# A change to a kernel

A Trainium2 kernel in raw Bass. Each change is traced through the code before it is run; then its result is given, and at the end why.

## The inputs

From the reference program:

~~~python
kernel_name = 'mk_flamingo_gated_d2_seqx_r8_b06e83'
~~~

The reference program's inputs, by name, type and shape:

~~~text
x: float32 [8, 256, 128]
ctx_1024: float32 [8, 512, 128]
g_xattn: float32 [2]
g_ffn: float32 [2]
L0_xattn_Wq: float32 [128, 128]
L0_xattn_bq: float32 [128]
L0_xattn_Wk: float32 [128, 128]
L0_xattn_bk: float32 [128]
L0_xattn_Wv: float32 [128, 128]
L0_xattn_bv: float32 [128]
L0_xattn_Wo: float32 [128, 128]
L0_xattn_bo: float32 [128]
L0_ffn_gate_w: float32 [8, 128]
L0_ffn_gate_b: float32 [8]
L0_ffn_w1: float32 [8, 512, 128]
L0_ffn_b1: float32 [8, 512]
L0_ffn_w2: float32 [8, 128, 512]
L0_ffn_b2: float32 [8, 128]
L1_xattn_sa_wq: float32 [128, 128]
L1_xattn_sa_bq: float32 [128]
L1_xattn_sa_wk: float32 [128, 128]
L1_xattn_sa_bk: float32 [128]
L1_xattn_sa_wv: float32 [128, 128]
L1_xattn_sa_bv: float32 [128]
L1_xattn_ln1_g: float32 [128]
L1_xattn_ln1_b: float32 [128]
L1_xattn_ca_wq: float32 [128, 128]
L1_xattn_ca_bq: float32 [128]
L1_xattn_ca_wk: float32 [128, 128]
L1_xattn_ca_bk: float32 [128]
L1_xattn_ca_wv: float32 [128, 128]
L1_xattn_ca_bv: float32 [128]
L1_xattn_ln2_g: float32 [128]
L1_xattn_ln2_b: float32 [128]
L1_xattn_fc1_w: float32 [128, 512]
L1_xattn_fc1_b: float32 [512]
L1_xattn_fc2_w: float32 [512, 128]
L1_xattn_fc2_b: float32 [128]
L1_xattn_ln3_g: float32 [128]
L1_xattn_ln3_b: float32 [128]
L1_ffn_g1: float32 [128]
L1_ffn_g2: float32 [128]
L1_ffn_wq: float32 [128, 128]
L1_ffn_wk: float32 [128, 32]
L1_ffn_wv: float32 [128, 32]
L1_ffn_wo: float32 [128, 128]
L1_ffn_gate: float32 [128, 4]
L1_ffn_w1: float32 [4, 128, 384]
L1_ffn_w2: float32 [4, 384, 128]
L1_ffn_w3: float32 [4, 128, 384]
~~~

## The kernel

This version passes the check below. Parts that the changes do not touch are left out, as marked.

~~~python
from contextlib import ExitStack
import numpy as np
import concourse.bass as bass
import concourse.mybir as mybir
from concourse.alu_op_type import AluOpType as ALU
F32 = mybir.dt.float32
BF16 = mybir.dt.bfloat16
ACT = mybir.ActivationFunctionType
AX = mybir.AxisListType
P = 128
D = 128
B = 8
SQ = 256
QT = SQ // P
SC = 512
HEADS = 16
HD = D // HEADS
PARTS = 3
ROWS = PARTS * PARTS * HD
MROW = ROWS
KROWS = MROW + PARTS
GH = 4
# ... lines 23 to 29 stand in the diff
HALF = B // 2
GT = HALF * QT
TILE = 256
NT = HALF * SQ // TILE + E0 - 1
WRING = 4
WCOLS = 2 * H0 + H0 // P + D
E1, H1 = 4, 384
T1 = H1 // P
HF = 512
BLK = 512
NBLK = B * SQ // BLK
BT = BLK // P
EPS = 1e-5
EPS_RMS = 1.1920928955078125e-07
class Att:
    def __init__(self, name, keys, own_kv, rope, wo, tail):
        self.name, self.keys, self.own_kv, self.rope, self.wo, self.tail = name, keys, own_kv, rope, wo, tail
        self.kt = keys // P
        self.slots = HEADS * self.kt * SQ // 1024
        self.hps = HEADS // self.slots
        self.gs = self.slots // NG
        self.lead = 2 * self.gs + 1
        self.avs = self.kt // 2
    def units(self, s):
        return 1 if self.rope and s % self.gs else 2
# ... lines 55 to 62 left out
def att(n):
    return ATTS[n // B]
def run_of(n):
    return next((lo, hi) for lo, hi in RUNS if lo <= n < hi)
MISC_KINDS = ("xT", "q", "k", "v", "maxT", "ctx", "aT", "proj", "nT", "f.back", "f.nT", "m0.gate", "m0.rank",
              "m0.xT", "m0.down", "m1.gate", "m1.down")
E_KINDS = ("E", "m0.h", "f.h", "m1.h")
def post_items(n):
    a = att(n)
# ... lines 72 to 83 left out
def s_units(n, s, u):
    out = [("S", n, (s, u))]
    a = att(n)
    gs = a.gs
    if u == a.units(s) - 1 and s % gs == gs - 1:
        out.append(("maxsplit", n, s // gs))
    return out
def s_plan(lo, hi):
    plan = {(n, s): [] for n in range(lo, hi) for s in range(att(n).slots)}
    plan[None] = []
    for n in range(lo, hi):
        a = att(n)
        for t in range(a.slots):
# ... lines 97 to 101 left out
            else:
                p = att(n - 1)
# ... lines 104 to 157 left out
        last = HALF * g + HALF - 1
        n = last + 1
        for p, kind in ((11, "m0.gate"), (12, "m0.choose"), (13, "m0.rank")):
# ... lines 161 to 219 left out
def body(n, plan):
# ... lines 221 to 249 left out
        for p, st in post_items(n - 1).items():
# ... lines 251 to 267 left out
    for s in range(a.slots):
        ahead = [(m, t, u) for m, t in plan[(n, s)] for u in range(att(m).units(t))]
        units = [s_units(*x) for x in ahead]
        if s >= a.gs:
            units += [[("AV", n, (s // a.gs - 1, x))] for x in range(a.avs) if (x + 1) * a.gs // a.avs - 1 == s % a.gs]
        elif n > lo:
            p = att(n - 1)
            units += [[("AV", n - 1, (NG - 1, x))] for x in range(p.avs) if (x + 1) * a.gs // p.avs - 1 == s]
# ... lines 276 to 283 left out
        out.append(("E", n, s))
# ... lines 285 to 290 left out
    last, gaps = len(units) - 1, max(1, len(rest) - 1)
# ... lines 292 to 298 left out
def project(n):
    steps = [("q", n, None), ("qsplit", n, None), ("k", n, None), ("ksplit", n, 0)]
    if att(n).kt > 2:
        steps.append(("ksplit", n, 1))
    return steps
def start_steps(plan):
# ... lines 305 to 309 left out
    for k, (n, s) in enumerate(plan[None]):
        for u in range(2):
            out += s_units(n, s, u)
        if k == att(0).gs:
            out += [("maxT", 0, 0), ("qstore", 1, None), ("kstore", 1, None), ("loadin", 2, None)]
    return out + [("xstat", 2, None)]
def moe1_steps():
    n, last = N - 1, NBLK - 1
    post = [st for p, sts in sorted(post_items(n).items()) for st in sts]
    out = [("loadres", n, None)] + [("AV", n, (NG - 1, p)) for p in range(att(n).avs)]
    steps = E1 * T1 + 1
    extra = {k: [st] for k, st in zip((0, 1, 2, 4, 6, 7), post)}
    extra[7].append(("m1.xload", last, None))
    extra[steps] = [("m1.gate", last, None), ("m1.choose", last, 0)]
    for k in range(1, 5):
        extra[steps + k] = [("m1.choose", last, k)]
    for i in range(NBLK):
        for k in range(steps):
            out += expert_steps(i, k) + expert_down(i, k) + extra.get(i * steps + k, [])
        out.append(("m1.store", i, None))
        if i + 2 < NBLK:
            out.append(("m1.load", i + 2, None))
# ... lines 332 to 341 left out
def count(kinds, last=lambda st: True):
    at = {}
    for st in STEPS:
        if st[0] in kinds and last(st):
            at[st] = len(at)
    return at
# ... lines 348 to 353 stand in the diff
def slot(n, s):
    return SLOT[("E", n, s)]
# ... lines 356 to 362 stand in the diff
        if st[0] == "E":
            g = st[2] // att(st[1]).gs
            user[c] = ("av", group(st[1], g) + 1)
        elif st[0] == "f.h":
            user[c] = ("av", GROUP[("f.down", st[1], None)] + 1)
        else:
            user[c] = ("misc", MISC[("m1.down", st[1], st[2][0])] + 1)
    return user
RING_AT = count(("E", "f.h", "m1.h"))
# ... lines 372 to 374 left out
def in_count(n):
    return sum(IN_PER[att(m).name] for m in range(n % 2, n + 1, 2))
def out_count(n):
    return sum(OUT_PER[att(m).name] for m in range(n % 2, n + 1, 2))
def program(nc, dram, outs):
    es = ExitStack()
    with es:
        def sb(name, shape, dt=F32):
            return es.enter_context(nc.sbuf_tensor(name, shape, dt))
        def sem(name):
            return es.enter_context(nc.semaphore(name))
# ... lines 386 to 391 left out
        xs_rows = [scratch(f"xs_rows{g}", (NT * TILE, D)) for g in range(B // HALF)]
        ys_rows = [scratch(f"ys_rows{g}", (NT * TILE, D)) for g in range(B // HALF)]
# ... lines 394 to 398 left out
        RES = {"att0": ("x", "x1"), "att1": ("z", "y1"), "att2": ("y1", "y2"), "att3": ("z4", "u")}
        NEXT = {"att1": "att2", "att2": "ffn", "att3": "moe1"}
        def batch_rows(name, b):
# ... lines 402 to 409 stand in the diff
        identb = sb("identb", [P, P], BF16)
        wts = sb("wts", [P, 16, D])
        WI = {n: i for i, n in enumerate(("att0_q", "att0_k", "att0_v", "att0_o", "att1_q", "att1_k", "att1_v",
# ... lines 413 to 427 left out
        zeros = sb("zeros", [P, QT, GH])
        zero8 = zeros[:, :, :]
        wbig = sb("wbig", [P, max(3 * E1 * H1 + 2 * HF, WRING * WCOLS + GT * D)])
        w_0 = wbig[:, 0:WRING * WCOLS].rearrange("p (r c) -> p r c", r=WRING)
        zg = wbig[:, WRING * WCOLS:WRING * WCOLS + GT * D].rearrange("p (t d) -> p t d", t=GT)
        w1_1 = wbig[:, 0:E1 * H1].rearrange("p (e h) -> p e h", e=E1)
        w3_1 = wbig[:, E1 * H1:2 * E1 * H1].rearrange("p (e h) -> p e h", e=E1)
        w2_1 = wbig[:, 2 * E1 * H1:3 * E1 * H1].rearrange("p (e t d) -> p e t d", e=E1, t=H1 // P)
        fc1 = wbig[:, 3 * E1 * H1:3 * E1 * H1 + HF]
# ... lines 437 to 440 left out
        fc1b = sb("fc1b", [P, HF // P])
# ... lines 442 to 446 left out
        Qst = sb("Qst", [P, 2, HEADS, SQ], BF16)
        Vx = sb("Vx", [P, 2, SC // P, HEADS, VW])
        prob = sb("prob", [P, RING, 1024])
# ... lines 450 to 460 left out
        nmax = sb("nmax", [P, 4, QT, GH])
        mres = sb("mres", [P, 2, QT * GH])
        mparts = sb("mparts", [P, 4, QT, PARTS, GH], BF16)
        mrow = sb("mrow", [PARTS * GH, 2, SQ], BF16)
# ... lines 465 to 477 left out
        FB = sb("FB", [P, 6, BLK])
# ... lines 479 to 481 left out
        xs_T = FB[:, 1, :].rearrange("p (a c) -> p a c", a=2)
# ... lines 483 to 485 left out
        f_x, f_res, f_res2, f_out = FB[:, 0, :], as_rows(FB[:, 1, :]), as_rows(FB[:, 4, :]), as_rows(FB[:, 5, :])
        m1_x = [FB[:, 0, :], FB[:, 5, :], qk[:, 0:BLK], qk[:, BLK:2 * BLK]]
# ... lines 488 to 497 left out
        m0_hid = sb("m0_hid", [P, 2, H0 // P * TILE])
# ... lines 499 to 535 left out
        s_drained = sem("s_drained")
        e_filled = sem("e_filled")
        e_drained = sem("e_drained")
# ... lines 539 to 560 left out
        m0_win = [sem(f"m0_win{k}") for k in range(WRING)]
# ... lines 562 to 572 left out
        m1_gated = sem("m1_gated")
# ... lines 574 to 590 left out
        def _(sp):
            def first(dst, src):
                sp.dma_start(dst, src).then_inc(first_loaded, 16)
            def late(dst, src):
                sp.dma_start(dst, src).then_inc(late_loaded, 16)
            def step(kind, n, arg):
# ... lines 597 to 606 left out
                elif kind == "m0.down":
                    wait_drained(sp, (kind, n, arg))
                    dst = ys_rows[n][arg * TILE:(arg + 1) * TILE, :].rearrange("(t p) d -> p t d", p=P)
                    sp.dma_start(dst, ys_out[:, arg % 2, :, :]).then_inc(m0_ystored[arg % 2], 16)
                elif kind == "f.load":
# ... lines 612 to 616 left out
                    sp.dma_start(f_x, feat["ffn"][:, n * BLK:(n + 1) * BLK]).then_inc(f_loaded, 16)
                    sp.dma_start(f_res, block_rows("y2", n)).then_inc(f_loaded, 16)
                    sp.dma_start(f_res2, block_rows("x2", n)).then_inc(f_loaded, 16)
                elif kind == "f.store":
# ... lines 621 to 626 left out
                    else:
                        wait_drained(sp, ("f.nT", n, None))
                        sp.dma_start(feat["att3"][:, n * BLK:(n + 1) * BLK], fT).then_inc(f_stored, 16)
                elif kind == "m1.xload":
# ... lines 631 to 637 left out
                    sp.dma_start(m1_x[n], feat["moe1"][:, n * BLK:(n + 1) * BLK]).then_inc(m1_xin[n], 16)
# ... lines 639 to 651 left out
            def att_step(kind, n, arg):
                a, par, b = att(n), n % 2, n % B
                if kind == "weights":
                    if arg == 0:
                        sp.wait_ge(misc_filled, MISC[("m0.down", B // HALF - 1, NT - 1)] + 1)
                        sp.dma_start(fc1[:, :], dram["fc1"]).then_inc(w1_loaded, 16)
                    elif arg == 1:
                        sp.dma_start(fc2[:, :, :], dram["fc2"]).then_inc(w1_loaded, 16)
                    else:
                        k = arg - 2
                        dst, src = ((w1_1, "w1_1"), (w3_1, "w3_1"), (w2_1, "w2_1"))[k // E1]
                        sp.dma_start(dst[:, k % E1], dram[src][:, k % E1]).then_inc(w1_loaded, 16)
# ... lines 664 to 687 left out
                elif kind == "qstore":
# ... lines 689 to 692 left out
                    dst = q_scr[par].rearrange("(t r) p c -> p t r c", r=PARTS)
                    for t in range(PARTS):
                        src = qp[:, t, :].unsqueeze(1).to_broadcast([P, PARTS, SQ])
                        sp.dma_start(dst[:, t, :, :], src).then_inc(q_stored[par], 16)
                elif kind == "kstore":
                    sp.wait_ge(k_split, n + 1)
                    dst = k_parts(par, a.keys).rearrange("(r t) p c -> p r t c", r=PARTS)
                    for r in range(PARTS):
                        sp.dma_start(dst[:, r, :, :], kp[:, :, 0:a.keys]).then_inc(k_stored[par], 16)
                elif kind == "loadqk":
                    if n >= 2:
# ... lines 704 to 706 left out
                        sp.wait_ge(e_filled, done)
# ... lines 708 to 710 left out
                    sp.dma_start(Qst[0:ROWS, par, hs, :], q_src[:, hs, :]).then_inc(qk_loaded[par][arg], 16)
# ... lines 712 to 723 left out
                elif kind == "nT":
# ... lines 725 to 729 left out
                    if a.name in NEXT:
                        dst = feat[NEXT[a.name]].rearrange("p (b c) -> b p c", c=SQ)
                        sp.dma_start(dst[b], nT[:, :]).then_inc(out_stored[par], 16)
# ... lines 733 to 754 left out
            for g in range(B // HALF):
                blank = dram["blank"].unsqueeze(0).to_broadcast([NT, TILE, D])
                sp.dma_start(xs_rows[g].rearrange("(n r) d -> n r d", r=TILE), blank).then_inc(blank_stored, 16)
# ... lines 758 to 762 left out
        def _(po):
# ... lines 764 to 793 left out
            def step(kind, n, arg):
# ... lines 795 to 799 left out
                elif kind == "ksplit":
# ... lines 801 to 804 left out
                    if arg == att(n).kt // 2 - 1:
# ... lines 806 to 808 left out
                elif kind == "maxsplit":
                    a, g = att(n), NG * n + arg
                    last_slot = (arg + 1) * a.gs - 1
                    po.wait_ge(max_split, g)
                    po.wait_ge(s_drained, UNIT[("S", n, (last_slot, a.units(last_slot) - 1))] + 1)
                    if g >= 4:
                        po.wait_ge(rows_landed[arg % 2], 16 * (g // 2) - 16)
                    src = nmax[:, arg, :, :]
                    r3 = mres[:, 0, :].rearrange("p (a b) -> p a b", a=QT)
                    dst = mparts[:, arg, :, :, :]
                    counted(po.tensor_tensor(dst[:, :, 0, :], src, zero8, ALU.add))
                    settled()
                    counted(po.tensor_tensor(r3, src, dst[:, :, 0, :], ALU.subtract))
                    settled()
                    counted(po.tensor_copy(dst[:, :, 1, :], r3))
                    settled()
                    po.tensor_tensor(dst[:, :, 2, :], r3, dst[:, :, 1, :], ALU.subtract).then_inc(max_split, 1)
# ... lines 826 to 829 left out
                elif kind in ("resid", "proj"):
                    po.wait_ge(rstd_ready, n)
                    po.wait_ge(stats_ready, n + 1)
                    rsqrt(LA, QT, att(n).tail == "rms").then_inc(rstd_ready, 1)
# ... lines 834 to 837 left out
                elif kind == "m0.wload":
                    po.wait_ge(m0_planned, 2 * n + 1)
                    if arg >= WRING:
                        wait_drained(po, ("m0.down", n, arg - WRING))
# ... lines 842 to 844 left out
                    po.indirect_dma_start(out=w_0[:, arg % WRING, :], out_offset=None, in_=dram["w_0"], in_offset=index) \
                        .then_inc(m0_win[arg % WRING], 16)
# ... lines 847 to 868 left out
        def _(act):
# ... lines 870 to 875 left out
            def prob_free(st):
                if RING_AT[st] >= RING:
                    which, need = USER[RING_AT[st] - RING]
                    act.wait_ge(av_filled if which == "av" else misc_filled, need)
# ... lines 880 to 893 stand in the diff
                elif kind == "xT":
                    act.wait_ge(misc_filled, MISC[st] + 1)
                    act.activation(inT[:, n % 2, :], misc[:, 0:SQ], ACT.Copy).then_inc(misc_drained, 1)
                elif kind == "q" and not att(n).rope:
# ... lines 898 to 900 left out
                    c = CI[att(n).name + "_q"]
                    act.activation(qf[:, :], misc[:, 0:SQ], ACT.Identity, bias=qbias[:, c:c + 1], scale=SCALE) \
                        .then_inc(q_ready, 1)
                    act.wait_ge(q_ready, n + 1)
                    act.sem_inc(misc_drained, 1)
                elif kind == "k" and not att(n).rope:
                    keys = att(n).keys
# ... lines 908 to 910 left out
                    c = CI[att(n).name + "_k"]
                    act.activation(kf[:, 0:keys], misc[:, 0:keys], ACT.Identity, bias=cols[:, c:c + 1]) \
                        .then_inc(k_ready, 1)
                    act.wait_ge(k_ready, n + 1)
                    act.sem_inc(misc_drained, 1)
                elif kind == "maxT":
# ... lines 917 to 920 left out
                    act.activation(mrow[:, arg % 2, :], misc[0:PARTS * GH, :].bitcast(BF16)[:, 0:SQ], ACT.Copy) \
# ... lines 922 to 932 left out
                elif kind == "m0.gate" and n == 0:
                    act.wait_ge(late_loaded, LATE)
                    act.activation(below[:, :], below_f, ACT.Copy).then_inc(below_made, 1)
# ... lines 936 to 962 stand in the diff
                        .then_inc(av_drained, 1)
                elif kind == "f.nT":
                    act.wait_ge(misc_filled, MISC[st] + 1)
                    if n:
                        act.wait_ge(f_stored, 48 * n)
                    act.activation(fT, misc[:, :], ACT.Copy).then_inc(misc_drained, 1)
                elif kind == "m1.choose" and arg == 0:
# ... lines 970 to 980 stand in the diff
        def _(ve):
            ve.memset(Vx[:, :, :, :, :], 0.0)
            ve.drain()
# ... lines 984 to 993 left out
            def apply_norm(L, dst, src, t, rms=False):
                mv, rstd = L["mv"], L["rstd"]
                for i in range(t):
                    if rms:
                        last = ve.tensor_scalar(dst[:, i, :], src[:, i, :], rstd[:, i:i + 1], None, ALU.mult)
                    else:
                        last = ve.tensor_scalar(dst[:, i, :], src[:, i, :], mv[:, i, 0:1], rstd[:, i:i + 1],
                                                ALU.subtract, ALU.mult)
# ... lines 1002 to 1006 left out
            def one_hot(dst, src, e, tiles):
# ... lines 1008 to 1010 left out
                ve.tensor_reduce(top, src, AX.X, ALU.max)
# ... lines 1012 to 1014 left out
                ve.tensor_tensor(eq, eq, io, ALU.mult)
                ve.drain()
                ve.tensor_reduce(low, eq, AX.X, ALU.min)
                ve.drain()
                ve.tensor_tensor(dst, low.unsqueeze(2).to_broadcast(bc), io, ALU.is_equal)
                ve.drain()
            def step(kind, n, arg):
# ... lines 1022 to 1025 left out
                elif kind[0:3] == "m1.":
# ... lines 1027 to 1029 left out
            def att_step(kind, n, arg):
                st, a, par = (kind, n, arg), att(n), n % 2
                if kind == "S":
                    s, u = arg
                    c, g = UNIT[st], s // a.gs
                    ve.wait_ge(s_filled, c + 1)
                    if s % a.gs == 0 and u == 0 and NG * n + g >= 4:
# ... lines 1037 to 1053 stand in the diff
                    if n >= B:
                        ve.wait_ge(y_back[par], 16 * QT * ((n - B) // 2 + 1))
                        ve.scalar_tensor_tensor(out=xr[:, par, :, :], in0=yg[:, par, :, :], scalar=gate_of("moe0"),
                                                in1=xr[:, par, :, :], op0=ALU.mult, op1=ALU.add)
# ... lines 1058 to 1066 left out
                elif kind in ("q", "k") and a.rope:
                    first = 0 if kind == "q" else 2
                    dst, ready, done = (qf, q_ready, q_split) if kind == "q" else (kf, k_ready, k_split)
# ... lines 1070 to 1072 left out
                    ve.tensor_tensor(rt[:, 0, :], misc[:, 0:SQ], ropes[:, first, :], ALU.mult)
                    ve.tensor_tensor(rt[:, 1, :], misc[:, SQ:2 * SQ], ropes[:, first + 1, :], ALU.mult) \
                        .then_inc(misc_drained, 1)
                    ve.drain()
                    ve.tensor_tensor(dst[:, 0:SQ], rt[:, 0, :], rt[:, 1, :], ALU.add).then_inc(ready, 1)
                elif kind == "v":
# ... lines 1079 to 1083 left out
                    dst = Vx[:, par, 0:a.kt, :, 0:HD]
                    src = misc[:, 0:a.kt * D].rearrange("p (t h d) -> p t h d", t=a.kt, h=HEADS)
                    for t in range(a.kt):
                        if a.rope:
                            last = ve.tensor_copy(dst[:, t], src[:, t])
                        else:
                            bv = vecs[:, VI[a.name + "_bv"], :].rearrange("p (h d) -> p h d", h=HEADS)
                            last = ve.tensor_tensor(dst[:, t], src[:, t], bv, ALU.add)
                    last.then_inc(misc_drained, 1)
                elif kind == "ctx":
# ... lines 1094 to 1098 left out
                    ve.tensor_tensor(att_o[:, arg, :].rearrange("p (h d) -> p h d", h=HEADS), src[:, :, 0:HD],
                                     rden[:, :].unsqueeze(2).to_broadcast([P, HEADS, HD]), ALU.mult) \
                        .then_inc(misc_drained, 1)
                elif kind in ("resid", "proj"):
# ... lines 1103 to 1109 left out
                    else:
                        ve.wait_ge(misc_filled, MISC[st] + 1)
                        src = misc[:, 0:SQ].rearrange("p (t d) -> p t d", t=QT)
                        if a.tail == "gate":
# ... lines 1114 to 1116 left out
                            ve.scalar_tensor_tensor(out=new, in0=t3, scalar=gate_of("att0"), in1=old, op0=ALU.mult,
# ... lines 1118 to 1121 left out
                elif kind == "apply":
                    ve.drain()
                    ve.wait_ge(rstd_ready, n + 1)
                    dst = normed[:, par, :, :]
# ... lines 1126 to 1130 left out
                    else:
# ... lines 1132 to 1135 left out
                        if a.tail == "rms":
                            ve.tensor_tensor(dst, t3, over("att3_g", QT), ALU.mult).then_inc(norm_ready, 1)
                        else:
                            ve.tensor_tensor(t4, t3, over(a.name + "_g", QT), ALU.mult)
                            ve.drain()
                            ve.tensor_tensor(dst, t4, over(a.name + "_b", QT), ALU.add).then_inc(norm_ready, 1)
            def moe0_step(kind, n, arg):
# ... lines 1143 to 1173 left out
                elif kind == "m0.plan":
# ... lines 1175 to 1198 left out
                    else:
                        w = pl[:, 0:GT * E0].rearrange("p (j e) -> p j e", j=GT)
                        ve.tensor_tensor(w, ohs[:, :, :], te[:, :].unsqueeze(1).to_broadcast([P, GT, E0]), ALU.mult)
                        ve.drain()
                        ve.tensor_reduce(yb[:, :], w, AX.X, ALU.add)
                        ve.drain()
                        ve.scalar_tensor_tensor(out=ypos[:, n, :], in0=yb[:, :], scalar=float(TILE), in1=rank[:, :],
                                                op0=ALU.mult, op1=ALU.add).then_inc(m0_planned, 1)
                elif kind == "m0.down":
# ... lines 1208 to 1211 left out
                    b2 = w_0[:, arg % WRING, 2 * H0 + H0 // P:WCOLS].unsqueeze(1).to_broadcast([P, QT, D])
                    ve.tensor_tensor(ys_out[:, arg % 2, :, :], src, b2, ALU.add).then_inc(misc_drained, 1)
            def ffn_step(kind, n, arg):
# ... lines 1215 to 1224 left out
                elif kind == "f.gain":
                    ve.drain()
                    ve.tensor_tensor(f_res, f_res, over("ffn_g", BT), ALU.mult)
# ... lines 1228 to 1230 left out
                elif kind == "f.gate":
                    ve.drain()
                    ve.scalar_tensor_tensor(out=f_res2, in0=f_res, scalar=gate_of("ffn"), in1=f_res2, op0=ALU.mult,
# ... lines 1234 to 1240 left out
                elif kind == "f.gain1":
                    ve.drain()
                    ve.tensor_tensor(f_out, f_out, over("g1", BT), ALU.mult).then_inc(f_normed, 1)
            def moe1_step(kind, n, arg):
                st, par = (kind, n, arg), n % 2
                if kind == "m1.gate":
# ... lines 1247 to 1250 left out
                elif kind == "m1.choose":
# ... lines 1252 to 1256 left out
                    if arg == 0:
                        ve.tensor_reduce(mx[:, :], l, AX.X, ALU.max)
                        ve.drain()
                        ve.tensor_tensor(l2, l, wide(mx), ALU.subtract).then_inc(exp_in, 1)
                    elif arg == 1:
                        ve.wait_ge(exp_out, n + 1)
                        ve.tensor_reduce(mx[:, :], l3, AX.X, ALU.add)
# ... lines 1264 to 1266 left out
                        ve.tensor_tensor(l, l3, wide(mn), ALU.mult)
                    elif arg == 2:
                        one_hot(oh1[:, :, 0:E1], l, E1, BT)
                    elif arg == 3:
                        ve.scalar_tensor_tensor(out=l2, in0=oh1[:, :, 0:E1], scalar=-2.0, in1=l, op0=ALU.mult,
# ... lines 1272 to 1274 left out
                    else:
                        ve.tensor_tensor(l2, oh1[:, :, 0:E1], l3, ALU.add)
                        ve.drain()
                        ve.tensor_tensor(l3, l2, l, ALU.mult)
                        ve.drain()
                        ve.tensor_reduce(mx[:, :], l3, AX.X, ALU.add)
                        ve.drain()
                        ve.reciprocal(mn[:, :], mx[:, :])
                        ve.drain()
# ... lines 1284 to 1293 stand in the diff
                    ve.wait_ge(m1_loaded[par], 32 * (n // 2 + 1))
                    ve.drain()
                    for t in range(BT):
                        last = ve.scalar_tensor_tensor(out=acc[:, t, :], in0=misc[:, t * D:t * D + D],
                                                       scalar=comb[:, n, t, arg:arg + 1], in1=acc[:, t, :], op0=ALU.mult,
                                                       op1=ALU.add)
                    last.then_inc(misc_drained, 1)
                    if arg == E1 - 1:
                        ve.drain()
                        ve.scalar_tensor_tensor(out=m1_res2[par], in0=acc, scalar=gate_of("moe1"), in1=m1_res2[par],
                                                op0=ALU.mult, op1=ALU.add).then_inc(m1_made, 1)
# ... lines 1305 to 1308 left out
        def _(pe):
            pe.wait_ge(consts_made, 1)
            def step(kind, n, arg):
# ... lines 1312 to 1316 left out
                elif kind[0:2] == "f.":
                    ffn_step(kind, n, arg)
                elif kind[0:3] == "m1.":
# ... lines 1320 to 1330 stand in the diff
                return last
            def att_step(kind, n, arg):
                st, a, par = (kind, n, arg), att(n), n % 2
                Ks = k_heads(a.keys)
                if kind == "S":
                    s, u = arg
# ... lines 1337 to 1352 stand in the diff
                            last = pe.matmul(o[:, w - P:w], identb[:, :], maskb[:, 0, :], start=False, stop=True)
# ... lines 1354 to 1378 stand in the diff
                                continue
                            last = pe.matmul(o, Ks[0:KROWS, par, h, t * P:t * P + P], Qst[0:KROWS, par, h, :],
# ... lines 1381 to 1391 stand in the diff
                        for hh in range(GH):
                            h = GH * g + hh
                            place, off = RING_AT[("E", n, h // a.hps)] % RING, (h % a.hps) * a.kt + t
                            w = P if a.rope and t == 1 else SQ
                            last = pe.matmul(av_ps[VW * hh:VW * hh + VW, SQ - w:SQ], Vx[:, par, t, h, :],
                                             prob[:, place, off * SQ:off * SQ + w], start=(t == 0),
                                             stop=(t == a.kt - 1))
# ... lines 1399 to 1403 left out
                elif kind in ("q", "k"):
# ... lines 1405 to 1411 left out
                    if a.rope:
# ... lines 1413 to 1415 left out
                elif kind == "v":
                    kv = inT if a.own_kv else ctxT
                    for t in range(a.kt):
# ... lines 1419 to 1421 left out
                elif kind == "maxT":
                    pe.wait_ge(max_split, NG * n + arg + 1)
                    for t in range(QT):
                        last = pe.transpose(misc[0:PARTS * GH, :].bitcast(BF16)[:, t * P:t * P + P],
# ... lines 1426 to 1442 left out
            def moe0_step(kind, n, arg):
# ... lines 1444 to 1459 left out
                    pe.matmul(total, onesb[:, :], ohb[:, 0, :], start=True, stop=False)
                    pe.matmul(total, onesb[:, :], ohb[:, 1, :], start=False, stop=True).then_inc(misc_filled, 1)
                elif kind == "m0.xT":
# ... lines 1463 to 1478 stand in the diff
                            last = pe.matmul(misc[:, t * D:t * D + D], tokens,
                                             w_0[:, arg % WRING, H0 + x * P:H0 + x * P + P], start=x == 0,
                                             stop=x == H0 // P - 1)
                    last.then_inc(misc_filled, 1)
# ... lines 1483 to 1501 stand in the diff
                                         start=t == 0, stop=t == HF // P - 1)
                    last.then_inc(av_filled, 1)
                elif kind == "f.back":
# ... lines 1505 to 1509 left out
            def moe1_step(kind, n, arg):
                st, par = (kind, n, arg), n % 2
                if kind == "m1.gate":
                    pe.wait_ge(m1_xin[n], 16)
                    for t in range(BT):
                        last = pe.matmul(misc[:, t * E1:t * E1 + E1], m1_x[n][:, t * P:t * P + P], gw1[:, :],
# ... lines 1516 to 1528 stand in the diff
                        for t in range(T1):
                            tokens = prob[:, RING_AT[("m1.h", n, (arg, t))] % RING, x * P:x * P + P]
# ... lines 1531 to 1535 left out
def kernel(**inputs):
# ... lines 1537 to 1567 left out
    w_0 = np.concatenate([
        a["L0_ffn_w1"].transpose(0, 2, 1),
        a["L0_ffn_w2"].transpose(0, 2, 1).reshape(E0, H0 // P, P, D).transpose(0, 2, 1, 3).reshape(E0, P, H0),
        a["L0_ffn_b1"].reshape(E0, H0 // P, P).transpose(0, 2, 1), np.broadcast_to(a["L0_ffn_b2"][:, None, :], (E0, P, D))],
        axis=2)
    tri = (np.arange(E0)[None, :] <= np.arange(E0)[:, None]).reshape(1, -1)
    m0c = np.concatenate([i, np.broadcast_to(np.arange(HALF) * TILE, (P, HALF)), np.broadcast_to(np.arange(NT), (P, NT)),
                          np.broadcast_to(tri, (P, E0 * E0)), i < k], axis=1)
    host = {
# ... lines 1577 to 1583 left out
        "w_0": c(w_0.reshape(E0 * P, WCOLS)), "m0c": c(m0c.astype(f32)), "blank": np.zeros((TILE, D), f32),
        "fc1": a["L1_xattn_fc1_w"], "fc1b": c(a["L1_xattn_fc1_b"].reshape(HF // P, P).T),
        "fc2": c(a["L1_xattn_fc2_w"].reshape(HF // P, P, D).transpose(1, 0, 2)),
        "w1_1": c(a["L1_ffn_w1"].transpose(1, 0, 2)), "w3_1": c(a["L1_ffn_w3"].transpose(1, 0, 2)),
# ... lines 1588 to 1597 left out
~~~

## The check

Each version is built for the chip and then run in the instruction-level simulator with its race detector on. The run must end, and the outputs must be finite and agree with the reference within bounds. A version can fail by a data race, a semaphore race, a deadlock, NaN or inf, wrong values, a read of memory that it has not written, or a refusal by the build. The simulator fills memory that was never written with NaN and refuses most reads of bytes that still belong to an earlier tile.

## Change 1, to the kernel above

~~~diff
--- before.py
+++ after.py
@@ -23,7 +23,7 @@
 NG = HEADS // GH
 VW = 32
 SCALE = float(HD) ** -0.5
-RING = 8
+RING = 9
 TWO_ONES = float(np.array(0x3F803F80, np.uint32).view(np.float32))
 BIG = -1.0e30
 E0, H0 = 8, 512
@@ -348,6 +348,11 @@
 MISC = count(MISC_KINDS)
 SLOT = count(E_KINDS)
 UNIT = count(("S",))
+EBANKS, SBANKS = 3, 3
+def half_at(st, half):
+    return 2 * SLOT[st] + half
+def halves_done(st):
+    return 2 * SLOT[st] + 2
 GROUP = count(("AV", "f.down"), lambda st: st[0] != "AV" or st[2][1] == att(st[1]).avs - 1)
 M1MUL = count(("m1.mul",))
 SLOT_STEP = {c: st for st, c in SLOT.items()}
@@ -356,7 +361,7 @@
 def group(n, g):
     return GROUP[("AV", n, (g, att(n).avs - 1))]
 def heads_done(n, h):
-    return slot(n, h // att(n).hps - 1) + 1
+    return halves_done(("E", n, h // att(n).hps - 1))
 def ring_users():
     user = {}
     for st, c in RING_AT.items():
@@ -402,8 +407,8 @@
             return rows[name].rearrange("(b t p) d -> b p t d", p=P, t=QT)[b]
         def block_rows(name, i):
             return rows[name][i * BLK:(i + 1) * BLK, :].rearrange("(t p) d -> p t d", p=P)
-        e_ps = es.enter_context(nc.psum_tensor("e_ps", [P, 2, 1024], F32))
-        s_ps = es.enter_context(nc.psum_tensor("s_ps", [P, 2, 512], F32))
+        e_ps = es.enter_context(nc.psum_tensor("e_ps", [P, EBANKS, 512], F32))
+        s_ps = es.enter_context(nc.psum_tensor("s_ps", [P, SBANKS, 512], F32))
         av_ps = es.enter_context(nc.psum_tensor("av_ps", [P, 512], F32))
         misc = es.enter_context(nc.psum_tensor("misc", [P, 512], F32))
         ident = sb("ident", [P, P])
@@ -880,14 +885,14 @@
             def step(kind, n, arg):
                 st = (kind, n, arg)
                 if kind == "E":
-                    a, c = att(n), SLOT[st]
-                    act.wait_ge(e_filled, c + 1)
+                    a = att(n)
                     prob_free(st)
-                    dst, src = prob[:, RING_AT[st] % RING, :], e_ps[:, c % 2, :]
-                    if a.rope:
-                        dst = dst.rearrange("p (h c) -> p h c", h=a.hps)[:, :, 0:SQ + P]
-                        src = src.rearrange("p (h c) -> p h c", h=a.hps)[:, :, 0:SQ + P]
-                    act.activation(dst, src, ACT.Exp).then_inc(e_drained, 1)
+                    w = SQ + P if a.rope else 2 * SQ
+                    for half in range(2):
+                        x = half_at(st, half)
+                        act.wait_ge(e_filled, x + 1)
+                        act.activation(prob[:, RING_AT[st] % RING, half * 512:half * 512 + w], e_ps[:, x % EBANKS, 0:w],
+                                       ACT.Exp).then_inc(e_drained, 1)
                 elif kind == "AV" and st in GROUP:
                     act.wait_ge(av_filled, GROUP[st] + 1)
                     act.activation(OT[:, n % 2, arg[0], :], av_ps[:, 0:SQ], ACT.Copy).then_inc(av_drained, 1)
@@ -936,27 +941,27 @@
                 elif kind == "m0.xT":
                     act.wait_ge(misc_filled, MISC[st] + 1)
                     if arg >= 2:
-                        act.wait_ge(e_filled, SLOT[("m0.h", n, arg - 2)] + 1)
+                        act.wait_ge(e_filled, halves_done(("m0.h", n, arg - 2)))
                     act.activation(xs_T[:, arg % 2, :], misc[:, 0:TILE], ACT.Copy).then_inc(misc_drained, 1)
                 elif kind == "m0.h":
-                    c = SLOT[st]
-                    act.wait_ge(e_filled, c + 1)
                     if arg >= 2:
                         act.wait_ge(misc_filled, MISC[("m0.down", n, arg - 2)] + 1)
-                    for t in range(H0 // P):
-                        b1 = w_0[:, arg % WRING, 2 * H0 + t:2 * H0 + t + 1]
-                        last = act.activation(m0_hid[:, arg % 2, t * TILE:(t + 1) * TILE],
-                                              e_ps[:, c % 2, t * TILE:(t + 1) * TILE], ACT.Relu, bias=b1)
-                    last.then_inc(e_drained, 1)
+                    for half in range(2):
+                        x = half_at(st, half)
+                        act.wait_ge(e_filled, x + 1)
+                        for u in range(2):
+                            t = 2 * half + u
+                            b1 = w_0[:, arg % WRING, 2 * H0 + t:2 * H0 + t + 1]
+                            last = act.activation(m0_hid[:, arg % 2, t * TILE:(t + 1) * TILE],
+                                                  e_ps[:, x % EBANKS, u * TILE:(u + 1) * TILE], ACT.Relu, bias=b1)
+                        last.then_inc(e_drained, 1)
                 elif kind == "f.h":
-                    c = SLOT[st]
-                    act.wait_ge(e_filled, c + 1)
                     prob_free(st)
-                    for u in range(2):
-                        t = 2 * arg + u
-                        last = act.activation(prob[:, RING_AT[st] % RING, u * BLK:(u + 1) * BLK],
-                                              e_ps[:, c % 2, u * BLK:(u + 1) * BLK], ACT.Relu, bias=fc1b[:, t:t + 1])
-                    last.then_inc(e_drained, 1)
+                    for half in range(2):
+                        x, t = half_at(st, half), 2 * arg + half
+                        act.wait_ge(e_filled, x + 1)
+                        act.activation(prob[:, RING_AT[st] % RING, half * BLK:(half + 1) * BLK], e_ps[:, x % EBANKS, :],
+                                       ACT.Relu, bias=fc1b[:, t:t + 1]).then_inc(e_drained, 1)
                 elif kind == "f.down":
                     act.wait_ge(av_filled, GROUP[st] + 1)
                     act.activation(ysb, av_ps[:, :], ACT.Identity, bias=cols[:, CI["fc2_b"]:CI["fc2_b"] + 1]) \
@@ -970,11 +975,14 @@
                     act.wait_ge(exp_in, n + 1)
                     act.activation(lg3[:, :, 0:E1], lg2[:, :, 0:E1], ACT.Exp).then_inc(exp_out, 1)
                 elif kind == "m1.h":
-                    c = SLOT[st]
-                    act.wait_ge(e_filled, c + 1)
+                    x = half_at(st, 0)
                     prob_free(st)
-                    act.activation(prob[:, RING_AT[st] % RING, 0:BLK], e_ps[:, c % 2, 0:BLK], ACT.Silu) \
+                    act.wait_ge(e_filled, x + 1)
+                    act.activation(prob[:, RING_AT[st] % RING, 0:BLK], e_ps[:, x % EBANKS, :], ACT.Silu) \
                         .then_inc(e_drained, 1)
+                    act.wait_ge(e_filled, x + 2)
+                    act.wait_ge(e_drained, x + 1)
+                    act.sem_inc(e_drained, 1)
             for st in STEPS:
                 step(*st)
         @block.vector
@@ -1037,17 +1045,17 @@
                         ve.wait_ge(max_split, NG * n + g - 3)
                     if a.kt == 4:
                         h = s
-                        ve.tensor_reduce(nmax[:, g, u, h % GH:h % GH + 1], s_ps[:, c % 2, :], AX.X, ALU.max,
+                        ve.tensor_reduce(nmax[:, g, u, h % GH:h % GH + 1], s_ps[:, c % SBANKS, :], AX.X, ALU.max,
                                          negate=True).then_inc(s_drained, 1)
                     elif a.rope:
                         k = s % a.gs * a.units(0) + u
                         dst = nmax[:, g, 1, 2 * k - 2:2 * k] if k else nmax[:, g, 0, :]
-                        ve.tensor_reduce(dst, s_ps[:, c % 2, :].rearrange("p (h k) -> p h k", h=2 if k else GH), AX.X,
+                        ve.tensor_reduce(dst, s_ps[:, c % SBANKS, :].rearrange("p (h k) -> p h k", h=2 if k else GH), AX.X,
                                          ALU.max, negate=True).then_inc(s_drained, 1)
                     else:
                         h = 2 * s + u
                         ve.tensor_reduce(nmax[:, g, :, h % GH:h % GH + 1],
-                                         s_ps[:, c % 2, :].rearrange("p (t k) -> p t k", t=QT), AX.X, ALU.max,
+                                         s_ps[:, c % SBANKS, :].rearrange("p (t k) -> p t k", t=QT), AX.X, ALU.max,
                                          negate=True).then_inc(s_drained, 1)
                 elif kind == "xstat":
                     ve.wait_ge(x_loaded[par], 16 * (n // 2 + 1))
@@ -1284,10 +1292,10 @@
                         ve.tensor_tensor(comb[:, n, :, :], l3, wide(mn), ALU.mult)
                 elif kind == "m1.mul":
                     h = ("m1.h", n, arg)
-                    c = SLOT[h]
+                    x = half_at(h, 1)
                     hid = prob[:, RING_AT[h] % RING, 0:BLK]
-                    ve.wait_ge(e_drained, c + 1)
-                    ve.tensor_tensor(hid, e_ps[:, c % 2, BLK:2 * BLK], hid, ALU.mult).then_inc(m1_gated, 1)
+                    ve.wait_ge(e_drained, x + 1)
+                    ve.tensor_tensor(hid, e_ps[:, x % EBANKS, :], hid, ALU.mult).then_inc(m1_gated, 1)
                 elif kind == "m1.down":
                     acc = m1_res[par]
                     ve.wait_ge(misc_filled, MISC[st] + 1)
@@ -1320,11 +1328,12 @@
                     moe1_step(kind, n, arg)
                 else:
                     att_step(kind, n, arg)
-            def slot_free(c):
-                pe.wait_ge(e_drained, c - 1)
-                kind, n, arg = SLOT_STEP[c - 2]
-                if kind == "m1.h":
-                    pe.wait_ge(m1_gated, M1MUL[("m1.mul", n, arg)] + 1)
+            def half_free(x):
+                if x >= EBANKS:
+                    pe.wait_ge(e_drained, x - EBANKS + 1)
+                    kind, n, arg = SLOT_STEP[(x - EBANKS) // 2]
+                    if kind == "m1.h" and (x - EBANKS) % 2:
+                        pe.wait_ge(m1_gated, M1MUL[("m1.mul", n, arg)] + 1)
             def turn(dst, src, tiles):
                 for t in range(tiles):
                     last = pe.transpose(dst[:, t * P:t * P + P], src(t), ident[:, :])
@@ -1337,16 +1346,16 @@
                     c = UNIT[st]
                     if u == 0 and s % (a.slots // QUARTERS) == 0:
                         pe.wait_ge(qk_loaded[par][s // (a.slots // QUARTERS)], 32 * (n // 2 + 1))
-                    if c >= 2:
-                        pe.wait_ge(s_drained, c - 1)
+                    if c >= SBANKS:
+                        pe.wait_ge(s_drained, c - SBANKS + 1)
                     if a.kt == 4:
-                        last = pe.matmul(s_ps[:, c % 2, :], Qst[0:ROWS, par, s, u * P:u * P + P], Ks[0:ROWS, par, s, :],
+                        last = pe.matmul(s_ps[:, c % SBANKS, :], Qst[0:ROWS, par, s, u * P:u * P + P], Ks[0:ROWS, par, s, :],
                                          start=True, stop=True)
                     elif a.rope:
                         g, k = s // a.gs, s % a.gs * a.units(0) + u
                         heads, t, w = (range(2 * k - 2, 2 * k), 1, SQ) if k else (range(GH), 0, P)
                         for x, h in enumerate(heads):
-                            o = s_ps[:, c % 2, x * w:x * w + w]
+                            o = s_ps[:, c % SBANKS, x * w:x * w + w]
                             h += GH * g
                             pe.matmul(o, Qst[0:ROWS, par, h, t * P:t * P + P], Ks[0:ROWS, par, h, 0:w], start=True,
                                       stop=False)
@@ -1354,25 +1363,23 @@
                     else:
                         h = 2 * s + u
                         for t in range(QT):
-                            last = pe.matmul(s_ps[:, c % 2, t * SQ:t * SQ + SQ], Qst[0:ROWS, par, h, t * P:t * P + P],
+                            last = pe.matmul(s_ps[:, c % SBANKS, t * SQ:t * SQ + SQ], Qst[0:ROWS, par, h, t * P:t * P + P],
                                              Ks[0:ROWS, par, h, 0:SQ], start=True, stop=True)
                     last.then_inc(s_filled, 1)
                 elif kind == "E":
-                    c = SLOT[st]
-                    if c == 0:
+                    if SLOT[st] == 0:
                         pe.wait_ge(operands_set, 16)
                     if arg % a.gs == 0:
                         g = arg // a.gs
                         pe.wait_ge(rows_landed[g % 2], 16 * ((NG * n + g) // 2 + 1))
-                    if c >= 2:
-                        slot_free(c)
-                    for hh in range(a.hps):
-                        h = arg * a.hps + hh
-                        for t in range(a.kt):
-                            col = (hh * a.kt + t) * SQ
-                            o = e_ps[:, c % 2, col:col + SQ]
+                    for half in range(2):
+                        x = half_at(st, half)
+                        half_free(x)
+                        for u in range(2):
+                            h, t = arg * a.hps + (2 * half + u) // a.kt, (2 * half + u) % a.kt
+                            o = e_ps[:, x % EBANKS, u * SQ:(u + 1) * SQ]
                             if a.rope and t == 1:
-                                o = e_ps[:, c % 2, col:col + P]
+                                o = e_ps[:, x % EBANKS, u * SQ:u * SQ + P]
                                 pe.matmul(o, Ks[0:KROWS, par, h, P:SQ], Qst[0:KROWS, par, h, P:SQ], start=True,
                                           stop=False)
                                 last = pe.matmul(o, identb[:, :], maskb[:, 1, :], start=False, stop=True)
@@ -1381,11 +1388,11 @@
                                              start=True, stop=not a.rope)
                             if a.rope:
                                 last = pe.matmul(o[:, 0:P], identb[:, :], maskb[:, 1, :], start=False, stop=True)
-                    last.then_inc(e_filled, 1)
+                        last.then_inc(e_filled, 1)
                 elif kind == "AV":
                     g, t0 = arg
                     if t0 == 0:
-                        pe.wait_ge(e_drained, slot(n, (g + 1) * a.gs - 1) + 1)
+                        pe.wait_ge(e_drained, halves_done(("E", n, (g + 1) * a.gs - 1)))
                         if group(n, g):
                             pe.wait_ge(av_drained, group(n, g))
                     for t in range(t0 * a.kt // a.avs, (t0 + 1) * a.kt // a.avs):
@@ -1463,16 +1470,19 @@
                     pe.wait_ge(m0_xin[arg % 2], 16 * (m0_tile(n, arg) + 1))
                     turn(misc, lambda t: xs_in[:, arg % 2, t, :], QT).then_inc(misc_filled, 1)
                 elif kind == "m0.h":
-                    c = SLOT[st]
                     pe.wait_ge(m0_win[arg % WRING], 16 * (w_uses(n, arg) + 1))
                     wait_drained(pe, ("m0.xT", n, arg))
-                    slot_free(c)
-                    for t in range(H0 // P):
-                        last = pe.matmul(e_ps[:, c % 2, t * TILE:(t + 1) * TILE], w_0[:, arg % WRING, t * P:t * P + P],
-                                         xs_T[:, arg % 2, :], start=True, stop=True)
-                    last.then_inc(e_filled, 1)
+                    for half in range(2):
+                        x = half_at(st, half)
+                        half_free(x)
+                        for u in range(2):
+                            t = 2 * half + u
+                            last = pe.matmul(e_ps[:, x % EBANKS, u * TILE:(u + 1) * TILE],
+                                             w_0[:, arg % WRING, t * P:t * P + P], xs_T[:, arg % 2, :], start=True,
+                                             stop=True)
+                        last.then_inc(e_filled, 1)
                 elif kind == "m0.down":
-                    pe.wait_ge(e_drained, SLOT[("m0.h", n, arg)] + 1)
+                    pe.wait_ge(e_drained, halves_done(("m0.h", n, arg)))
                     for t in range(QT):
                         for x in range(H0 // P):
                             tokens = m0_hid[:, arg % 2, x * TILE + t * P:x * TILE + t * P + P]
@@ -1483,19 +1493,17 @@
             def ffn_step(kind, n, arg):
                 st = (kind, n, arg)
                 if kind == "f.h":
-                    c = SLOT[st]
                     if n == 0:
                         pe.wait_ge(w1_loaded, W1)
                     pe.wait_ge(f_loaded, 48 * (n + 1))
-                    slot_free(c)
-                    for u in range(2):
-                        t = 2 * arg + u
-                        last = pe.matmul(e_ps[:, c % 2, u * BLK:(u + 1) * BLK], fc1[:, t * P:t * P + P], f_x,
-                                         start=True, stop=True)
-                    last.then_inc(e_filled, 1)
+                    for half in range(2):
+                        x, t = half_at(st, half), 2 * arg + half
+                        half_free(x)
+                        pe.matmul(e_ps[:, x % EBANKS, :], fc1[:, t * P:t * P + P], f_x, start=True, stop=True) \
+                            .then_inc(e_filled, 1)
                 elif kind == "f.down":
                     pe.wait_ge(av_drained, GROUP[st])
-                    pe.wait_ge(e_drained, SLOT[("f.h", n, 1)] + 1)
+                    pe.wait_ge(e_drained, halves_done(("f.h", n, 1)))
                     for t in range(HF // P):
                         place = RING_AT[("f.h", n, t // 2)] % RING
                         last = pe.matmul(av_ps[:, :], fc2[:, t, :], prob[:, place, (t % 2) * BLK:(t % 2 + 1) * BLK],
@@ -1516,13 +1524,14 @@
                                          start=True, stop=True)
                     last.then_inc(misc_filled, 1)
                 elif kind == "m1.h":
-                    c, (e, t) = SLOT[st], arg
+                    e, t = arg
                     if e == 0 and t == 0:
                         pe.wait_ge(m1_xin[n], 16)
-                    slot_free(c)
-                    pe.matmul(e_ps[:, c % 2, 0:BLK], w1_1[:, e, t * P:t * P + P], m1_x[n], start=True, stop=True)
-                    pe.matmul(e_ps[:, c % 2, BLK:2 * BLK], w3_1[:, e, t * P:t * P + P], m1_x[n], start=True,
-                              stop=True).then_inc(e_filled, 1)
+                    for half, w in ((0, w1_1), (1, w3_1)):
+                        x = half_at(st, half)
+                        half_free(x)
+                        pe.matmul(e_ps[:, x % EBANKS, :], w[:, e, t * P:t * P + P], m1_x[n], start=True, stop=True) \
+                            .then_inc(e_filled, 1)
                 elif kind == "m1.down":
                     pe.wait_ge(m1_gated, M1MUL[("m1.mul", n, (arg, T1 - 1))] + 1)
                     for x in range(BT):
~~~

### Trace

1. The diff in order, no judgement yet.
 - `RING` 8 → 9: `prob` slots, `RING_AT[...] % RING`, `prob_free`.
 - New `EBANKS, SBANKS = 3, 3`, `half_at`, `halves_done`; `heads_done` now counts halves.
 - `e_ps` becomes `[P, 3, 512]`, `s_ps` becomes `[P, 3, 512]`.
 - ACT `E`, `m0.xT`, `m0.h`, `f.h`, `m1.h`: one e_filled wait and one e_drained increment per half.
 - VE `S` (`c % SBANKS`) and `m1.mul` (half 1).
 - PE `slot_free` → `half_free`; `S`, `E`, `AV`, `m0.h`, `m0.down`, `f.h`, `f.down`, `m1.h`.

2. PSUM space. Before: e_ps 2·4096 B = 4 banks, s_ps 2, av_ps 1, misc 1, total 8. After: 3+3+1+1 = 8. Each 512-column fp32 half is 2048 B, exactly one bank. It fits.

3. SBUF. `prob` is `[P, RING, 1024]` fp32: 32 KiB becomes 36 KiB per partition. The largest printed buffers (wbig 22592 B, Qst 16 KiB, Vx 16 KiB, FB 12 KiB, wts 8 KiB, m0_hid 8 KiB, prob 36 KiB) are far under the roughly 208 KiB usable, but many declarations are left out, so the total cannot be formed.

4. Half arithmetic for `E`. With kt=2, hps=2: half 0 gives h=2·arg, t=0,1; half 1 gives h=2·arg+1. ACT writes prob at half·512, and AV reads `off*SQ` with off=(h%2)·2+t: offsets 0, 256, 512, 768. They agree. With kt=4, hps=1: (2·half+u)//4=0, so h=arg and t=2·half+u; AV reads off=t. They agree.

5. Rope columns. u=0 fills 0:256, u=1 fills 256:384. ACT has w=384 and writes prob 512·half to +384. AV reads t=1 with w=P at offset 256, that is 256:384. Does any reader touch 384:512? No, `w = P if a.rope and t == 1`. Does the u=1 `start=True` break u=0's sum in the same bank? It clears only bits, and u=0's mask matmul has already been issued; matmuls complete in order, so the u=0 data stays.

6. Bank reuse. Half x uses bank x%3 and its previous occupant is x−3. `half_free` waits e_drained ≥ x−2. x=0,1,2: no wait. x=3: needs 1, the drain of half 0. A middle trip, x=100: needs 98, so half 97 drained. ACT increments in slot order, one per half in every kind, so the count names the right half. The exception is `m1.h` half 1, read by VE: x−3 odd and kind `m1.h` adds `m1_gated >= M1MUL+1`. The same rule holds on the last slot. ACT and VE thus never read a bank PE is writing.

7. `m1.h` on ACT. Silu of half 0 makes e_drained x+1; then `wait_ge(e_filled, x + 2)`, `wait_ge(e_drained, x + 1)`, `sem_inc(e_drained, 1)`. Could the sequencer's increment overtake the Silu? The Trainium skill warns that sequencer increments do not await engine work; here the wait on x+1 closes it. VE waits e_drained ≥ half_at(h,1)+1 = 2c+2, which follows both Silu completion and the w3 matmul. It then reads prob and bank x%3 safely. Later ACT increments are issued after the sem_inc, so no other increment can meet that value.

8. Does `f.h`, `m0.h` or `m1.h` write a whole half before it is read? f.h: one 512-column matmul per half, bias column t=2·arg+half. m0.h: two 256-column matmuls, t=2·half+u, same t on ACT. m1.h: w1 in half 0, w3 in half 1. All columns read are written, and each e_filled increment sits on the half's last matmul, which closes them.

9. Converted counts. AV waits 2·c+2 of the group's last slot; m0.down and f.down likewise; m0.xT waits e_filled 2c+2 before overwriting xs_T. Before, each was c+1 in slots, so the conversion is exact. `sp.wait_ge(e_filled, done)` takes `done` from left-out lines; `heads_done`, the printed function producing such counts, is converted. Other e_filled or e_drained waits in omitted lines cannot be checked.

10. Deadlock. PE's slot c half 1 (x=2c+1) now needs e_drained ≥ 2c−1, which is ACT's half 0 of slot c−1; formerly only slot c−2 was required. That is tighter. ACT's slot c−1 must pass `prob_free`. In ring slots with RING=8 the old need was the user of (c−2)−8 = c−10; now it is (c−1)−9 = c−10. The same AV gates PE at the same place. For kt=4 (gs=4), ring 4g is reused at 4g+9, while AV of group g ends in iteration 4g+7, earlier in the sequence. For m0.h, half 0 needs only m0.down of arg−2. For m1.h, ring r−9 belongs to the expert three back in running order (T1=3), whose down is earlier, or, for the first nine m1.h steps, to an attention E slot, whose AV is earlier. ACT's second m1.h wait needs half 1 of the same slot, which PE issues after half 0 of c−1 has drained. `half_free(2c)` needs m1_gated of c−2, as before. No cycle shows.

11. Ring reuse data hazards. ACT writing ring r waits for the user of r−9, exactly the previous occupant of r%9; AV and m1.down use the same `% RING`. `USER` is built without RING. PE has finished reading when av_filled or misc_filled arrives. Closed.

12. `s_ps` with three banks. c≥3 waits s_drained ≥ c−2, the drain of unit c−3; c=3 needs 1. VE reads c%3 in all three branches and PE writes c%3 in all three. `maxsplit` waits on unit numbers, unaffected. nmax reuse has its own max_split wait. The S operands Qst and Ks are reused only after E of those heads, later than S.

13. Operand legality: ACT and VE read PSUM fp32, matmul outputs stay in one bank, no GpSimd PSUM access is added; m1.mul has one PSUM input. Legal.

14. Weighing: no fault found in printed lines. The riskiest new access is VE's read of `m1.h` half 1 under a shared e_drained count. It is closed by the ACT waits before `sem_inc` and by the m1_gated term in `half_free`. Residual doubt lies in omitted waits and the 4 KiB growth. The forecast is that the check passes.

Verdict before the run: it passes the check (chance of passing: 86 in 100).

### Result

The version passed the check. It also gave the right result on a Trainium2 chip.

## Why change 1 passed

A near version deadlocked:

~~~text
DeadlockException: Deadlock detected!
simulate(): machine quiescent with 11 timeline(s) still parked — deadlock:
  Core 0: PE waits for ACT, ACT waits for PE.
  Core 0: PE is stuck at I-17317 (Matmult, kernel.py:1387): e_drained (Sem135) is 540 and must be >= 541. ACT I-6662 (Activation, kernel.py:963) would add 1, but comes 1 instruction after I-6661, where ACT is stuck; 383 more instructions would add to it.
  Core 0: ACT is stuck at I-6661 (EventSemaphore, just before kernel.py:963): av_filled (Sem136) is 76 and must be >= 77. PE I-17336 (Matmult, kernel.py:1403) would add 1, but comes 16 instructions after I-17317, where PE is stuck; 55 more instructions would add to it.
[cut]
~~~

From that version to this one:

~~~diff
--- before.py
+++ after.py
@@ -24,5 +24,5 @@
 VW = 32
 SCALE = float(HD) ** -0.5
-RING = 8
+RING = 9
 TWO_ONES = float(np.array(0x3F803F80, np.uint32).view(np.float32))
 BIG = -1.0e30
~~~

The change could most easily have broken at the tighter bank wait. Half 1 of slot c has x = 2c+1, and `pe.wait_ge(e_drained, x - EBANKS + 1)` now needs half 0 of slot c−1 drained. The old `slot_free` needed only slot c−2. ACT must therefore pass `prob_free` one slot sooner, before PE reaches a later AV. `RING = 9` gives that slot back: the wait falls on the ring slot nine back, not eight.

The near version keeps `RING = 8`. PE's E matmul needs 541, so x = 543, half 1 of slot 271, waiting for half 540, half 0 of slot 270. ACT has drained 540 halves, slots 0 to 269. It is parked before its `f.h` activation, so slot 270 is an `f.h` step. There `prob_free` wants `av_filled` at 77, but the AV matmul that would add it comes 16 instructions after the stuck matmul on PE's in-order stream. Each waits for the other. With nine slots the wait names an earlier ring slot, likely one whose user is already counted in the 76.

The deciding rule comes from the code: a ring slot's earlier user must precede, in PE order, the matmul that waits for that slot's drain. The message shows the cycle. The passing version also gave the right result on the chip.

The trace in hindsight. Step 10 decided it: it found the wait "tighter" and computed (c−2)−8 = (c−1)−9 = c−10, which is what separates the two versions. Step 1 misreads `m0.xT`: there ACT has a single e_filled wait, on both halves, and increments misc_drained, not e_drained, as step 9 correctly treats it; the verdict does not rest on it. Step 10's example for kt=4, "ring 4g is reused at 4g+9", counts E slots alone; `f.h` also takes ring slots, and the near version stuck at one. The general sum covers that case. Step 14 named the `m1.h` half 1 read as riskiest; the tightest place shown was an E matmul behind an `f.h` drain. Steps 3 and 9 left doubts on omitted declarations and waits, and step 12's reuse of Qst and Ks rested on left-out lines; the simulator pass settles these for the simulator, and the right chip result agrees.

To carry over. When PSUM slots are split into halves over fewer banks, recompute which earlier drain each producer wait now needs, then follow that drain through the consumer's own buffer-ring wait and check that the ring's last user still precedes the producer in its engine's order.
